# A change to a kernel

A Trainium2 kernel in raw Bass. Each change is traced through the code before it is run; then its result is given, and at the end why.

## The inputs

From the reference program:

~~~python
kernel_name = 'mk_decoder_postln_d2_seqx_r8_2d2056'
~~~

The reference program's inputs, by name, type and shape:

~~~text
x: float32 [2, 512, 128]
ctx_768: float32 [2, 77, 96]
mask_BxS_bf1: bool [2, 512]
mask_BxS2_bf1: bool [2, 77]
L0_attn_w_attn: float32 [128, 384]
L0_attn_w_proj: float32 [128, 128]
L0_xattn_Wq: float32 [128, 128]
L0_xattn_Wk: float32 [96, 128]
L0_xattn_Wv: float32 [96, 128]
L0_xattn_W_film_in: float32 [128, 256]
L0_xattn_b_film_in: float32 [256]
L0_xattn_W_film_out: float32 [128, 256]
L0_xattn_b_film_out: float32 [256]
L0_xattn_g_norm_in: float32 [128]
L0_xattn_b_norm_in: float32 [128]
L0_xattn_g_norm_out: float32 [128]
L0_xattn_b_norm_out: float32 [128]
L0_xattn_g_ffn: float32 [128]
L0_xattn_b_ffn: float32 [128]
L0_xattn_W1: float32 [128, 512]
L0_xattn_b1: float32 [512]
L0_xattn_W2: float32 [512, 128]
L0_xattn_b2: float32 [128]
L0_xattn_log_dt: float32 [128]
L0_xattn_A_re: float32 [128, 64]
L0_xattn_A_im: float32 [128, 64]
L0_xattn_C_re: float32 [128, 64]
L0_xattn_C_im: float32 [128, 64]
L0_xattn_D_skip: float32 [128]
L0_xattn_mod_gate: float32 []
L0_ffn_sim_matrix: float32 [128, 16]
L0_ffn_gates: float32 [16]
L0_ffn_q_proj: float32 [16, 128, 64]
L0_ffn_k_proj: float32 [16, 128, 64]
L0_ffn_v_proj: float32 [16, 128, 64]
L0_ffn_o_proj: float32 [16, 64, 128]
L1_attn_Wq: float32 [64, 128]
L1_attn_Wk: float32 [64, 128]
L1_attn_Wv: float32 [64, 128]
L1_attn_Qc: float32 [8, 64, 64]
L1_attn_Vc: float32 [8, 64, 128]
L1_attn_Wa_w: float32 [512, 128]
L1_attn_Wa_b: float32 [512]
L1_attn_Wo: float32 [128, 1024]
L1_attn_gamma: float32 [128]
L1_attn_beta: float32 [128]
L1_xattn_Wq: float32 [128, 128]
L1_xattn_bq: float32 [128]
L1_xattn_Wk: float32 [96, 128]
L1_xattn_bk: float32 [128]
L1_xattn_Wv: float32 [96, 128]
L1_xattn_bv: float32 [128]
L1_xattn_Wo: float32 [128, 128]
L1_xattn_bo: float32 [128]
L1_ffn_Wg: float32 [128, 16]
L1_ffn_W1: float32 [16, 128, 256]
L1_ffn_b1: float32 [16, 256]
L1_ffn_W11: float32 [16, 128, 256]
L1_ffn_b11: float32 [16, 256]
L1_ffn_W2: float32 [16, 256, 128]
L1_ffn_b2: float32 [16, 128]
L1_ffn_Ws1: float32 [128, 512]
L1_ffn_bs1: float32 [512]
L1_ffn_Ws11: float32 [128, 512]
L1_ffn_bs11: float32 [512]
L1_ffn_Ws2: float32 [512, 128]
L1_ffn_bs2: float32 [128]
~~~

## The kernel

This version passes the check below. Parts that the changes do not touch are left out, as marked.

~~~python
from contextlib import ExitStack
import numpy as np
import concourse.bass as bass
from concourse import mybir
F32 = mybir.dt.float32
BF16 = mybir.dt.bfloat16
U8 = mybir.dt.uint8
U32 = mybir.dt.uint32
ALU = mybir.AluOpType
ACT = mybir.ActivationFunctionType
AX = mybir.AxisListType
P = 128
B, T, C = 2, 512, 128
NT = B * T // P
HT = NT // B
# ... lines 16 to 54 left out
        self.core, self.uses = core, [0] * BANKS
# ... lines 56 to 104 left out
        self.core, self.at, self.end = core, at, end
# ... lines 106 to 112 left out
        self.core.tiles[name] = self(name, shape, dt)
# ... lines 114 to 116 left out
        self.core = core
# ... lines 118 to 125 left out
class Norm:
    def __init__(self, core):
        self.core = core
# ... lines 129 to 137 left out
    def dve(self, dve, step, src, dst, eps=1e-5, ready=None):
        k = self.on_dve % 2
        self.on_dve += 1
        var, root, square = self.var[:, k], self.root[:, k], self.square[:, k]
        for i in range(HT):
            step.mark(dve.bn_stats(self.stats[:, k, i], src[:, i]))
        step.wait()
        for i in range(HT):
            step.mark(dve.bn_aggr(self.mean_var[:, k, i], self.stats[:, k, i]))
        step.wait()
        dve.tensor_scalar(var, self.mean_var[:, k, :, 1], eps, None, ALU.add).then_inc(self.variance_ready, 1)
        dve.wait_ge(self.root_ready, self.on_dve)
        step(dve.tensor_tensor(square, root, root, ALU.mult))
        step(dve.scalar_tensor_tensor(square, square, -0.5, var, ALU.mult, ALU.mult))
        step(dve.scalar_tensor_tensor(root, square, 1.5, root, ALU.add, ALU.mult))
        for i in range(HT):
            ins = dve.tensor_scalar(dst[:, i], src[:, i], self.mean_var[:, k, i, 0:1], root[:, i:i + 1],
                                    ALU.subtract, ALU.mult)
            if ready is None:
                step.mark(ins)
            else:
                ins.then_inc(ready, 1)
# ... lines 160 to 162 left out
    def act(self, act, step):
# ... lines 164 to 167 left out
        act.activation(self.root[:, k], self.log[:, k], ACT.Exp, scale=-0.5).then_inc(self.root_ready, 1)
# ... lines 169 to 175 left out
    plan = [("lin", "ident", None, F32, None)]
# ... lines 177 to 192 left out
    core.ident16, core.bias16 = (core.tile(n, [P, P], BF16) for n in ("ident16", "bias16"))
    core.size = core.tile("x_size", [P, NT + NE])
    core.gates = core.nc.dram_tensor("ea_gates", [NE, B, T], F32, kind="Internal").ap()
    core.rounded, core.w_split = core.sem("ea_operands_rounded"), core.sem("ea_weights_split")
# ... lines 197 to 200 left out
    core.experts_at = core.room("experts_room", EXPERTS_ROOM, core.experts)
    core.first_at = core.room("first_room", FIRST_ROOM, core.early)
    core.first = Region(core, core.first_at, core.first_at + FIRST_ROOM)
# ... lines 204 to 208 left out
    plan = send(core, [p if p[0] == "x" else (p[0], whole(core.tiles[p[1]]), io[p[1]] if p[4] is None else p[4])
                for p in plan])
    core.to_load_first = [p for p in plan if p[0] == "ssk"]
    core.to_load = [p for p in plan if p[0] != "ssk"]
def load_waves(core, waves, experts):
    io = core.io
    core.waves_to_load = send(core, [("kernel_dft", whole(waves.resident(n, [P, LT, T])), io[n].rearrange("(l p) f -> p l f", p=P))
                for n in ("cos_lag", "sin_lag")])
    experts.resident("w_qkv", list(io["w_qkv"].shape))
    experts.resident("w_o", [P, NE // 2, P])
    core.experts_to_load = send(core, [("ea", whole(core.tiles["w_qkv"]), io["w_qkv"]),
                ("ea", whole(core.tiles["w_o"]), io["w_o"].rearrange("(j e) d c -> (e d) j c", e=2))])
def whole(tile):
    return tile[tuple(slice(None) for _ in tile.shape)]
def late(core, plan, group, name, shape=None, dt=F32, src=None):
# ... lines 224 to 227 left out
    io, plan = core.io, []
# ... lines 229 to 236 left out
    io, plan = core.io, []
# ... lines 238 to 241 left out
    core.slots = core.nc.dram_tensor("em_slots", [SLOTS * P, ROW], F32, kind="Internal").ap()
    core.results = core.nc.dram_tensor("em_results", [(2 * NT + SLOTS) * P, P], F32, kind="Internal").ap()
    core.pool_dma = [core.sem(f"em_pool_dma{n}_landed") for n in range(NT)]
# ... lines 245 to 257 left out
        core.loaded[group] = (core.sem(f"{group}_loaded"), n)
    return plan
def linear_attention(core, sb, kernel, x, out):
# ... lines 261 to 299 left out
    plan = []
# ... lines 301 to 318 left out
    def half(b):
        return slice(HT * b, HT * b + HT)
# ... lines 321 to 437 left out
    def vector(dve, step):
# ... lines 439 to 488 left out
        def norm(b):
            core.norm.dve(dve, step, out[:, half(b)], out[:, half(b)], ready=out_ready)
        return {"heads": heads, "features": features_of, "mask": mask, "carry": carry, "divide": divide, "add": add,
                "norm": norm}
# ... lines 493 to 499 left out
class StateSpaceKernel:
# ... lines 501 to 505 left out
        self.core, self.t = core, core.tiles
# ... lines 507 to 527 left out
    def half(self, n):
        return slice(n * P // 2, (n + 1) * P // 2)
# ... lines 530 to 544 left out
    def small_waves(self, act):
# ... lines 546 to 548 left out
        act.activation(small[0][:, :], self.zr[:, :], ACT.Tanh, scale=0.5).then_inc(self.tanh_ready, 1)
        act.wait_ge(self.small_fraction, 1)
        act.activation(small[2][:, :], small[1][:, :], ACT.Sin, scale=turn).then_inc(self.small_sines, 1)
        act.activation(small[3][:, :], small[1][:, :], ACT.Sin, scale=turn / 2).then_inc(self.small_sines, 1)
    def near_turns(self, act, n):
        act.wait_ge(self.turn_ready, 1)
        for b in range(LB):
            act.activation(self.wave[n][:, :, b], self.turn[:, :], ACT.Identity, scale=float(b),
                           bias=self.t["ssk_phase"][:, 1 + n:2 + n]).then_inc(self.angles, 1)
    def far_turns(self, act):
        for a in range(LA):
            act.activation(self.angle[:, :, a], self.turn[:, :], ACT.Identity, scale=float(LB * a),
# ... lines 561 to 573 left out
    def sine(self, act, which, n):
        x = self.flat(which, n)
        act.wait_ge(self.fractions, self.turn_of(which, n))
        act.activation(x, x, ACT.Sin, scale=-float(2 * np.pi)).then_inc(self.sines, 1)
    def near_sizes_of(self, act):
        act.wait_ge(self.z_ready, 1)
        for b in range(LB):
            act.activation(self.near[:, :, b], self.zr[:, :], ACT.Exp, scale=float(b)).then_inc(self.sizes, 1)
    def far_sizes_of(self, act, lags):
        act.wait_ge(self.fractions, self.turn_of("far", 1))
        for a in lags:
            act.activation(self.far[:, :, a], self.zr[:, :], ACT.Exp, scale=float(LB * a)
# ... lines 586 to 601 left out
        th, sin, half, em, cm, re, im, nr, ni, q = (self.small[n][:, :] for n in (0, 2, 3, 4, 5, 6, 7, 8, 9, 1))
# ... lines 603 to 637 left out
            for n, weight in enumerate((self.small[5], self.small[4])):
                w = self.wave[n][:, d]
                step.mark(pool.tensor_tensor(w, w, spread(weight[:, d], 2, shape), ALU.mult))
        step.wait()
        for d in parts:
            w = [x[:, d] for x in self.wave]
            step.mark(pool.tensor_tensor(w[0], w[0], w[1], ALU.add))
        step.wait()
        pool.wait_ge(self.sizes, LB)
        for d in parts:
            pool.tensor_tensor(self.near[:, d], self.wave[0][:, d], self.near[:, d], ALU.mult).then_inc(self.near_done, 1)
    def far_product(self, dve, n):
        dve.wait_ge(self.sines, self.turn_of("far", n))
        dve.wait_ge(self.sizes, LB + LA)
        far = self.far[:, self.half(n)]
        dve.tensor_tensor(far, self.angle[:, self.half(n)], far, ALU.mult).then_inc(self.far_done, 1)
    def multiply(self, pe, slot):
        slot.claim(pe)
        pe.wait_ge(self.near_done, 4)
        pe.wait_ge(self.far_done, 2)
        for d in range(P // 4):
            for j in range(4):
                ins = pe.matmul(slot.ps[32 * j:32 * j + LA, d * LB:(d + 1) * LB], self.far[:, 32 * j + d],
                                self.near[:, 32 * j + d], start=True, stop=True, skip_group_check=True)
        ins.then_inc(slot.filled, 1)
    def turn_lags(self, sp, slot, lags):
        slot.taken(sp)
        for j in range(4):
            sp.dma_start(self.scratch[:, 32 * j:32 * j + 32].rearrange("(a b) d -> a b d", b=LB),
                         lags[32 * j:32 * j + 32]).then_inc(self.taps_out, 16)
        sp.wait_ge(self.taps_out, 64)
        sp.dma_start(self.t["taps"][:, :, :], self.scratch.rearrange("(l p) d -> p l d", p=P)
                     ).then_inc(self.taps_in, 16)
        sp.wait_ge(self.taps_in, 16)
def cross_attention_ssm(core, x, x_ready, out):
    nc = core.nc
    t = core.tiles
    H = 4
    sb, late = core.first, core.tail
    def sem(name):
        return core.sem("xa_" + name)
    ident = t["ident"]
    rows = {n: t["rows"][:, a:b] for n, (a, b) in core.rows.items()}
    bias = {n: t["cols"][:, a:b] for n, (a, b) in core.cols.items()}
    xT = sb("xa_xT", [P, HT, P])
    qT = sb("xa_qT", [P, HT, P])
    k_wide = sb("xa_k_wide", [P, B, H, G])
    v = sb("xa_v", [G, B, P])
    mask_bias = sb("xa_mask_bias", [P, B, G])
    text_weight = sb("xa_text_weight", [P, NT])
    ones = sb("xa_ones", [1, P])
    score = sb("xa_score", [P, 2, H, G])
    left = sb("xa_left", [P, 2, H, G])
    top = sb("xa_top", [P, 2, 4, H, 8])
    prob = sb("xa_prob", [P, 2, H, G])
    total = sb("xa_total", [P, 2, H])
    mean = sb("xa_mean", [P, NT, G])
    u = sb("xa_u", [P, NT, P])
    film_const = sb("xa_film_const", [P, 2, 2, P])
    norm_cols = sb("xa_norm_cols", [P, 2])
    b1 = sb("xa_b1_moved", [P, 4])
    for name in ("taps", "kernel_re", "kernel_im"):
        late.resident(name, [P, LT, P])
    meanT = late("xa_meanT", [G, NT, P])
    cT = late("xa_cT", [P, NT, P])
    film = late("xa_film", [P, NT, 4, P])
    part = [late(f"xa_part{n}", [P, LT, P]) for n in range(4)]
    yr, yi = part[0], part[2]
    xt = late("xa_xt", [P, NT, P])
    lags = late("xa_lags", [P, LB, HD2])
    h = late("xa_h", [P, NT, P])
    hT = late("xa_hT", [P, NT, P])
    x_bias = late("xa_x_bias", [P, NT, P])
    w1 = late("xa_w1_scaled", [P, 4 * P])
    up = t["far"][:, :, :].rearrange("p a b -> p (a b)").rearrange("p (j g t) -> p j g t", j=4, g=NT)
    plan = ["keys", "values", "consts", "xT0", "q0"] + [f"s{g}" for g in range(HT)]
    plan += ["xT1", "q1"] + [f"s{g}" for g in range(HT, NT)]
    ring = core.ring.plan(plan, range(6))
    work = {b: {"mean": [f"meanT{b}"], "film": [f"c{b}"] + [f"film{g}" for g in range(HT * b, HT * b + HT)],
                "forth": [f"xr{b}", f"xi{b}"], "back": [f"y{b}"],
# ... lines 718 to 726 stand in the diff
    selected, shifted = sem("selected"), sem("shifted")
    exps = sem("exps")
    mean_ready = sem("mean_ready")
    weighed, total_ready = sem("weighed"), sem("total_ready")
    w1_ready = sem("w1_ready")
    carried_ready = sem("carried_ready")
    normed = sem("normed")
    u_ready = sem("u_ready")
    x_bias_ready = sem("x_bias_ready")
    skip_ready = sem("skip_ready")
    part_ready, y_ready = sem("part_ready"), sem("y_ready")
    biased = sem("biased")
    xt_ready = sem("xt_ready")
    h_ready = sem("h_ready")
    def half(b):
        return slice(HT * b, HT * b + HT)
    def filmed(eng, b):
        for g in range(HT * b, HT * b + HT):
            ring[f"film{g}"].taken(eng)
    keep_busy = KeepBusy(core, 7)
    def sync(sp):
        core.kernel.turn_lags(sp, ring["taps"], lags)
    def tensor(pe):
        def consts():
            core.wait_loaded(pe, "xa")
            s = ring["keys"]
            s.claim(pe)
            pe.matmul(s.ps[:, 0:B * G], t["xa_wk"][:, :], t["ctxT"][:, :, :], start=True,
                      stop=True).then_inc(s.filled, 1)
            s = ring["values"]
            s.claim(pe)
            for b in range(B):
                ins = pe.matmul(s.ps[0:G, b * P:(b + 1) * P], t["ctxT"][:, b], t["xa_wv"][:, :], start=True,
                                stop=True)
            ins.then_inc(s.filled, 1)
            pe.wait_ge(ones_ready, 1)
            s = ring["consts"]
            s.claim(pe)
            pe.matmul(s.ps[:, :], ones[:, :], t["film_bias"][:, :], start=True, stop=True).then_inc(s.filled, 1)
        def queries(b):
            pe.wait_ge(x_ready, HT * (b + 1))
            s = ring[f"xT{b}"]
            s.claim(pe)
            for i in range(HT):
                ins = pe.transpose(s.ps[:, i * P:(i + 1) * P], x[:, HT * b + i], ident[:, :])
            ins.then_inc(s.filled, 1)
            s.taken(pe)
            s = ring[f"q{b}"]
            s.claim(pe)
            pe.matmul(s.ps[:, :], t["xa_wq"][:, :], xT[:, :], start=True, stop=True).then_inc(s.filled, 1)
        def score(g):
            ring[f"q{g // HT}"].taken(pe)
            if g == 0:
                ring["keys"].taken(pe)
                pe.wait_ge(consts_ready, 1)
            s = ring[f"s{g}"]
            s.claim(pe)
            pe.matmul(s.ps[:, 0:H * G], qT[:, g % HT], k_wide[:, g // HT], start=True,
                      stop=True).then_inc(s.filled, 1)
        def columns_of():
            s = ring["norm_cols"]
            s.claim(pe)
            for n, name in enumerate(("g_ffn", "b_ffn")):
                ins = pe.matmul(s.ps[:, n:n + 1], rows[name][0:1, :], ones[:, 0:1], start=True, stop=True,
                                skip_group_check=True)
            ins.then_inc(s.filled, 1)
            s.taken(pe)
            s = ring["b1"]
            s.claim(pe)
            for j in range(4):
                ins = pe.matmul(s.ps[:, j:j + 1], t["xa_w1"][:, j * P:(j + 1) * P], norm_cols[:, 1:2], start=True,
                                stop=True, skip_group_check=True)
            ins.then_inc(s.filled, 1)
        def kernel_of():
            core.wait_loaded(pe, "kernel_dft")
            pe.wait_ge(core.kernel.taps_in, 16)
            for name, w in (("kernel_re", t["cos_lag"]), ("kernel_im", t["sin_lag"])):
                s = ring[name]
                s.claim(pe)
                for f in range(LT):
                    for l in range(LT):
                        ins = pe.matmul(s.ps[:, f * P:(f + 1) * P], w[:, l, f * P:(f + 1) * P], t["taps"][:, l],
# ... lines 809 to 852 left out
        def up_of(b):
            pe.wait_ge(h_ready, HT * (b + 1))
# ... lines 855 to 877 left out
        return {"consts": consts, "queries": queries, "score": score, "taps": lambda: core.kernel.multiply(pe, ring["taps"]),
                "columns": columns_of, "kernel": kernel_of, "mean": mean_of, "film": film_of, "forth": forth,
                "back": back, "up": up_of, "down": down, "busy": lambda: keep_busy(pe, x, 8)}
    def scalar(act, step):
# ... lines 882 to 890 left out
        def exp(g):
# ... lines 892 to 898 left out
        def gelu(b):
            if b == 0:
                ring["b1"].taken(act)
            for j in range(4):
                s = ring[f"up{b}{j}"]
                s.ready(act)
                act.activation(up[:, j, half(b)], s.ps[:, :].rearrange("p (i t) -> p i t", i=HT), ACT.Gelu,
                               bias=b1[:, j:j + 1]).then_inc(s.drained, 1)
        def taps():
            move("taps", lags[:, :, :], lambda s: s.ps[:, :].rearrange("p (d b) -> p b d", b=LB))
        def columns_of():
            move("norm_cols", norm_cols[:, :], lambda s: s.ps[:, 0:2])
            ring["norm_cols"].taken(act)
            act.mul(w1[:, :], t["xa_w1"][:, :], norm_cols[:, 0:1]).then_inc(w1_ready, 1)
        def kernel_of():
            for name in ("kernel_re", "kernel_im"):
# ... lines 915 to 924 left out
        return {"values": values, "queries": queries, "exp": exp, "context": context, "turned": turned, "gelu": gelu,
                "taps": taps, "columns": columns_of, "kernel": kernel_of, "round": round_experts}
    def gpsimd(pool, step):
# ... lines 928 to 945 left out
        def scale(b):
            hb = half(b)
            filmed(pool, b)
            pool.wait_ge(normed, b + 1)
            step(pool.tensor_tensor(u[:, hb], u[:, hb], film[:, hb, 0], ALU.mult))
            pool.tensor_tensor(u[:, hb], u[:, hb], film[:, hb, 1], ALU.add).then_inc(u_ready, 1)
        def skip(b):
            hb = half(b)
            pool.wait_ge(u_ready, b + 1)
            pool.tensor_tensor(xt[:, hb], u[:, hb], spread(rows["d_skip"], 1, [P, HT, P]),
                               ALU.mult).then_inc(skip_ready, 1)
            filmed(pool, b)
            pool.tensor_tensor(film[:, hb, 3], film[:, hb, 3], x[:, hb], ALU.add).then_inc(carried_ready, 1)
        def add_bias(b):
# ... lines 960 to 962 left out
            pool.tensor_tensor(u[:, half(b)], xt[:, half(b)], spread(rows["xa_b2"], 1, [P, HT, P]),
# ... lines 964 to 972 left out
        return {"shift": shift, "weigh": weigh, "average": average, "scale": scale, "skip": skip, "bias": move_bias,
                "add_bias": add_bias, "split": split_experts}
    def vector(dve, step):
        def norm_in(b):
            dve.wait_ge(x_ready, HT * (b + 1))
            core.norm.dve(dve, step, x[:, half(b)], u[:, half(b)])
            step.wait()
            step(dve.tensor_tensor(u[:, half(b)], u[:, half(b)], spread(rows["g_in"], 1, [P, HT, P]),
                                   ALU.mult))
            dve.tensor_tensor(u[:, half(b)], u[:, half(b)], spread(rows["b_in"], 1, [P, HT, P]),
                              ALU.add).then_inc(normed, 1)
        def select(g):
            k = g % 2
            s = ring[f"s{g}"]
            s.ready(dve)
            if g >= 2:
                dve.wait_ge(shifted, g - 1)
            dve.tensor_tensor(score[:, k], s.ps[:, 0:H * G].rearrange("p (h g) -> p h g", h=H),
                              spread(mask_bias[:, g // HT], 1, [P, H, G]), ALU.add).then_inc(s.drained, 1)
            s.taken(dve)
            for r in range(K_TOP // 8):
                src = left if r else score
                for hh in range(H):
                    if r:
                        dve.wait_ge(step.sem, step.n - (H - 1))
                    step.mark(dve.max(top[:, k, r, hh], src[:, k, hh]))
                for hh in range(H):
                    dve.wait_ge(step.sem, step.n - (H - 1))
                    ins = dve.match_replace(left[:, k, hh], top[:, k, r, hh], src[:, k, hh], SELECTED)
                    if r == K_TOP // 8 - 1 and hh == H - 1:
                        dve.wait_ge(step.sem, step.n)
                        ins.then_inc(selected, 1)
                    else:
                        step.mark(ins)
        def invert(g):
            k = g % 2
            dve.wait_ge(weighed, g + 1)
            if g >= 2:
                dve.wait_ge(mean_ready, g - 1)
            step(dve.tensor_reduce(total[:, k], prob[:, k], AX.X, ALU.add))
            step(dve.reciprocal(total[:, k], total[:, k]))
            dve.tensor_scalar(total[:, k], total[:, k], text_weight[:, g:g + 1], None,
                              ALU.mult).then_inc(total_ready, 1)
        def film_of(b):
            for g in range(HT * b, HT * b + HT):
                s = ring[f"film{g}"]
                s.ready(dve)
                dve.scalar_tensor_tensor(film[:, g].rearrange("p k c -> p (k c)"), s.ps[:, :],
                                         rows["mod_gate"],
                                         film_const[:, :, :, :].rearrange("p o k c -> p (o k c)"),
                                         ALU.mult, ALU.add).then_inc(s.drained, 1)
        def scale(b):
            hb = half(b)
            filmed(dve, b)
            dve.wait_ge(normed, b + 1)
            step(dve.tensor_tensor(u[:, hb], u[:, hb], film[:, hb, 0], ALU.mult))
            dve.tensor_tensor(u[:, hb], u[:, hb], film[:, hb, 1], ALU.add).then_inc(u_ready, 1)
        def multiply(b):
            kr, ki = t["kernel_re"], t["kernel_im"]
            if b == 0:
                ring["kernel_re"].taken(dve)
                ring["kernel_im"].taken(dve)
            xr, xi = ring[f"xr{b}"], ring[f"xi{b}"]
            xr.ready(dve)
            xi.ready(dve)
            if b:
                ring[f"y{b - 1}"].ready(dve)
            for n, (a, kk, sig) in enumerate(((xr, kr, part_ready), (xi, ki, part_ready),
                                              (xr, ki, xr.drained), (xi, kr, xi.drained))):
                dve.tensor_tensor(part[n][:, :], a.ps[:, :].rearrange("p (f d) -> p f d", f=LT),
                                  kk[:, :, :], ALU.mult).then_inc(sig, 1)
        def combine(b):
            dve.wait_ge(part_ready, 2 * b + 2)
            dve.tensor_tensor(yr[:, :], part[0][:, :], part[1][:, :], ALU.subtract).then_inc(y_ready, 1)
            ring[f"xr{b}"].taken(dve)
            ring[f"xi{b}"].taken(dve)
            dve.tensor_tensor(yi[:, :], part[2][:, :], part[3][:, :], ALU.add).then_inc(y_ready, 1)
            dve.wait_ge(y_ready, 2 * b + 2)
        def modulate(b):
            hb = half(b)
            s = ring[f"y{b}"]
            s.ready(dve)
            dve.wait_ge(skip_ready, b + 1)
            dve.tensor_tensor(xt[:, hb], s.ps[:, :].rearrange("p (i d) -> p i d", i=HT), xt[:, hb],
                              ALU.add).then_inc(s.drained, 1)
            s.taken(dve)
            step(dve.tensor_tensor(xt[:, hb], xt[:, hb], film[:, hb, 2], ALU.mult))
# ... lines 1060 to 1066 stand in the diff
            s.ready(dve)
            dve.wait_ge(biased, b + 1)
            dve.tensor_tensor(xt[:, hb], s.ps[:, :].rearrange("p (i c) -> p i c", i=HT), u[:, hb],
                              ALU.add).then_inc(s.drained, 1)
            s.taken(dve)
            core.norm.dve(dve, step, xt[:, hb], xt[:, hb])
            step.wait()
            step(dve.tensor_tensor(xt[:, hb], xt[:, hb], spread(rows["g_out"], 1, [P, HT, P]), ALU.mult))
            dve.wait_ge(x_bias_ready, b + 1)
            step(dve.tensor_tensor(xt[:, hb], xt[:, hb], x_bias[:, hb], ALU.add))
            core.norm.dve(dve, step, xt[:, hb], out[:, hb])
            if b < B - 1:
                var, root = core.norm.last()
                step(dve.tensor_tensor(core.size[:, hb], var, root, ALU.mult))
                step.mark(dve.scalar_tensor_tensor(core.size[:, hb], core.size[:, hb], float(C), root, ALU.mult,
                                                   ALU.mult))
        def setup():
            core.wait_loaded(dve, "xa")
            s = ring["keys"]
            s.ready(dve)
            for b in range(B):
                dve.tensor_tensor(k_wide[:, b], spread(s.ps[:, b * G:(b + 1) * G], 1, [P, H, G]),
                                  spread(t["head4_of"][:, :], 2, [P, H, G]), ALU.mult
                                  ).then_inc(consts_ready if b else s.drained, 1)
            step(dve.tensor_copy(mask_bias[:, :, :], t["mask_ctx"][:, :, :]))
            step.mark(dve.tensor_scalar(mask_bias[:, :, :], mask_bias[:, :, :], 1.0, -VERY_LOW, ALU.subtract,
                                        ALU.mult))
            step(dve.tensor_copy(text_weight[:, :], t["mask_text"][:, :]))
            step.mark(dve.tensor_scalar(text_weight[:, :], text_weight[:, :], 1.0 / H, None, ALU.mult))
            step.mark(dve.memset(total[:, :, :], 0.0))
            s = ring["consts"]
            s.ready(dve)
            const = s.ps[:, :].rearrange("p (o k c) -> p o k c", o=2, k=2)
            step.mark(dve.tensor_scalar(film_const[:, :, 0], const[:, :, 0], rows["mod_gate"], 1.0, ALU.mult,
                                        ALU.add))
            dve.tensor_scalar(film_const[:, :, 1], const[:, :, 1], rows["mod_gate"], None, ALU.mult
                              ).then_inc(s.drained, 1)
            s.taken(dve)
            step.wait()
        def move_b1():
            s = ring["b1"]
            s.ready(dve)
            dve.tensor_tensor(b1[:, :], s.ps[:, 0:4], bias["xa_b1"], ALU.add).then_inc(s.drained, 1)
        def begin():
# ... lines 1111 to 1117 stand in the diff
    lin_at = core.first.end - LIN_ROOM
    core.tail = Region(core, lin_at, core.first.end)
    experts = Region(core, core.experts_at, core.experts_at + EXPERTS_ROOM)
    kernel = core.kernel = StateSpaceKernel(core, experts)
    waves = Region(core, core.experts_at, core.experts_at + 2 * LT * T * 4)
    load_waves(core, waves, Region(core, waves.end, waves.end + 2 * LT * T * 4))
    high_and_low = Region(core, core.experts_at, waves.end)
    core.w_high, core.w_low = (high_and_low(f"w_qkv_{n}", [P, NE // 2, 3 * HD], F32R) for n in ("high", "low"))
    lin = linear_attention(core, Region(core, lin_at, core.first.end), kernel, x, mid)
    ssm = cross_attention_ssm(core, mid, lin["ready"], out)
    assert core.first.at <= lin_at
    with nc.Block() as block:
        @block.sync
        def _(sp):
            core.issue_loads(sp)
            sp.wait_ge(kernel.near_done, 4)
            for group, dst, src in core.waves_to_load:
                sp.dma_start(dst, src).then_inc(core.loaded[group][0], 16)
            ssm["sync"](sp)
            sp.wait_ge(kernel.far_done, 2)
            for group, dst, src in core.experts_to_load:
                sp.dma_start(dst, src).then_inc(core.loaded[group][0], 16)
        @block.tensor
        def _(pe):
            one, two = lin["tensor"](pe), ssm["tensor"](pe)
            for stage, g in lin["order"]():
                one[stage](g)
            two["consts"]()
            two["queries"](0)
            for g in range(HT):
                two["score"](g)
            two["queries"](1)
# ... lines 1150 to 1159 stand in the diff
            two["back"](0)
            two["mean"](1)
            two["film"](1)
            two["up"](0)
            two["forth"](1)
            two["down"](0)
            two["back"](1)
            two["up"](1)
            two["down"](1)
            two["busy"]()
        @block.scalar
        def _(act):
            step = core.steps(act, "act")
            one, two = lin["scalar"](act), ssm["scalar"](act, step)
            kernel.issue_loads(act)
            load_exp_and_log(act)
            kernel.rates(act)
            kernel.small_waves(act)
            one["features"](0)
            one["features"](1)
            for n in range(2):
                kernel.near_turns(act, n)
                kernel.wholes(act, "near", n)
            kernel.far_turns(act)
            for n in range(2):
                kernel.wholes(act, "far", n)
            kernel.near_sizes_of(act)
            core.norm.act(act, step)
            kernel.load_waves(act)
            for which in ("near", "far"):
                for n in range(2):
                    kernel.sine(act, which, n)
            load_exp_and_log(act)
            kernel.far_sizes_of(act, range(0, LA // 2))
            core.norm.act(act, step)
            kernel.far_sizes_of(act, range(LA // 2, LA))
            core.norm.act(act, step)
            two["values"]()
            two["queries"](0)
            two["exp"](0)
            two["queries"](1)
            two["taps"]()
            two["columns"]()
# ... lines 1203 to 1213 stand in the diff
            two["context"](1)
            two["turned"](0)
            two["gelu"](0)
            load_exp_and_log(act)
            core.norm.act(act, step)
            two["turned"](1)
            core.norm.act(act, step)
            two["gelu"](1)
            load_exp_and_log(act)
            for _ in range(2 * B - 1):
                core.norm.act(act, step)
            core.keep("act", step)
        @block.gpsimd
        def _(pool):
            step = core.steps(pool, "pool")
            one, two = lin["gpsimd"](pool), ssm["gpsimd"](pool, step)
            kernel.constants(pool)
            one["pads"]()
            for g in range(NT):
                one["strips"](g)
            kernel.near_product(pool, step)
# ... lines 1235 to 1246 stand in the diff
            two["add_bias"](0)
            for n in range(3):
                two["split"](n)
            two["add_bias"](1)
            core.keep("pool", step)
        @block.vector
        def _(dve):
            step = core.steps(dve, "dve")
            one, two = lin["vector"](dve, step), ssm["vector"](dve, step)
            kernel.turns(dve, step)
            one["heads"]()
            kernel.steps_to_weights(dve, step)
            one["features"](0)
            one["mask"](0)
            kernel.weights(dve, step)
            one["features"](1)
            two["begin"]()
            for g in range(NT):
                one["carry"](g)
                if g + 1 < NT:
                    one["mask"](g + 1)
                one["divide"](g)
                if g in (1, 2):
                    kernel.fraction(dve, "near", g - 1)
                elif g in (4, 5):
                    kernel.fraction(dve, "far", g - 4)
                if g:
                    one["add"](g - 1)
                if g == 5:
                    one["norm"](0)
            one["add"](NT - 1)
            one["norm"](1)
            two["setup"]()
            two["norm_in"](0)
            for n in range(2):
                kernel.far_product(dve, n)
# ... lines 1283 to 1289 stand in the diff
            two["invert"](2)
# ... lines 1291 to 1296 stand in the diff
            two["select"](6)
            two["invert"](5)
            two["multiply"](0)
            two["combine"](0)
            two["select"](7)
# ... lines 1302 to 1312 stand in the diff
            core.keep("dve", step)
NE, HD = 16, 64
def expert_attention(core, x, out):
    nc = core.nc
    t = core.tiles
    with ExitStack() as ctx:
        def sb(name, shape, dt=F32):
            return core.tile("ea_" + name, shape, dt, ctx)
        def sem(name):
            return ctx.enter_context(nc.semaphore("ea_" + name))
        ident = t["ident"]
        rows = {n: t["rows"][:, a:b] for n, (a, b) in core.rows.items()}
        QKV, PAIRS = 3 * HD, NE // 2
        xT = sb("xT", [P, NT, P])
        x_high, x_low = sb("x_high", [P, NT, P], F32R), sb("x_low", [P, NT, P], F32R)
        w_high = [sb("w_high", [P, NE // 2, QKV], F32R), core.w_high]
        w_low = [sb("w_low", [P, NE // 2, QKV], F32R), core.w_low]
        ident16, bias16 = core.ident16, core.bias16
        sim_square = sb("sim_square", [P, NE])
        ones = sb("ones", [P, P])
        size = core.size
        size_log = sb("size_log", [P, NT + NE])
        unit = sb("unit", [P, NT + NE])
        spare = sb("spare", [P, NT + NE])
        scale = sb("scale", [P, NT, NE])
        sigma = sb("sigma", [P, NE])
        logit = sb("logit", [P, NT, NE])
        gate = sb("gate", [P, NT, NE])
        rest = sb("rest", [P, NT, NE])
        chosen = sb("chosen", [P, NT, NE])
        second = sb("second", [P, NT, NE])
        best = sb("best", [P, NT, 8])
        few = sb("few", [P, NT])
        most = sb("most", [P, NT])
        gateT = sb("gateT", [NE, B, T])
        wide = sb("wide", [P, PAIRS, B, T])
        acc = sb("acc", [P, 2, QKV])
        qkv_rows = sb("qkv_rows", [P, 2, QKV])
        scaled_rows = sb("scaled_rows", [P, 2, NE // 2, QKV])
        qT, kT = sb("qT", [HD, NT, P]), sb("kT", [HD, NT, P])
        v2 = sb("v2", [P, NT, 2, HD])
        top = sb("top", [P, NT])
        total = sb("total", [P, NT])
        prob = sb("prob", [P, 2, HT * P])
        probT = sb("probT", [P, 2, HT, P])
        attT = sb("attT", [P, NT, P])
        NX = PAIRS
        mixed = sb("mixed", [P, NX, HT, P])
        res = sb("res", [P, NT, P])
        ring = core.ring.plan(["xT0", "size", "xT1", "logit"], range(4, BANKS))
        ring.update(core.ring.plan([f"unit{g}_{j}" for g in range(NT) for j in range(PAIRS)], range(4)))
        plan = []
        for g in range(NT + 1):
            plan += [f"att{g - 3}"] if g >= 3 else []
            plan += [f"s{g - 2}", f"pT{g - 2}"] if g >= 2 else []
            plan += [f"qkT{g - 1}"] if g >= 1 else []
        plan += [f"att{NT - 2}", f"s{NT - 1}", f"pT{NT - 1}", f"att{NT - 1}"]
        ring.update(core.ring.plan(plan, (4, 5, 6)))
        ring.update(core.ring.plan(["gateT0", "gateT1", "out0"], (7,)))
        ring.update(core.ring.plan(["out1"], (3,)))
        squares = sem("squares")
        exps, gating = sem("exps"), sem("gating")
        x_moved = sem("x_moved")
        lowered, gates_spread = sem("lowered"), sem("gates_spread")
        scaled, summed = sem("scaled"), sem("summed")
        v_ready, q_ready = sem("v_ready"), sem("q_ready")
        max_ready = sem("max_ready")
        weighed, mixed_used = sem("weighed"), sem("mixed_used")
        def half(b):
            return slice(HT * b, HT * b + HT)
        keep_busy = KeepBusy(core, 4)
        with nc.Block() as block:
            @block.sync
            def _(sp):
                core.issue_loads(sp)
                for b in range(B):
                    ring[f"gateT{b}"].taken(sp)
                sp.dma_start(core.gates[:, :, :], gateT[:, :, :]).then_inc(gates_spread, 16)
                sp.wait_ge(gates_spread, 16)
                for b in range(B):
# ... lines 1393 to 1520 left out
            def _(act):
                step = core.steps(act, "act")
                act.activation(sigma[:, :], rows["gates"], ACT.Exp, scale=-1.0).then_inc(exps, 1)
# ... lines 1524 to 1531 left out
                def scale_pair(g, j):
                    s = ring[f"unit{g}_{j}"]
                    s.ready(act)
                    for n in range(2):
                        e = 2 * j + n
                        ins = act.activation(scaled_rows[:, g % 2, j - 1 + n], s.ps[:, n * QKV:(n + 1) * QKV], ACT.Copy,
                                             scale=gate[:, g, e:e + 1])
# ... lines 1539 to 1559 left out
                step(act.activation(size_log[:, :], size[:, :], ACT.Ln, scale=float(2 ** 40)))
                act.activation(unit[:, :], size_log[:, :], ACT.Exp, scale=-0.5).then_inc(exps, 1)
# ... lines 1562 to 1592 left out
                for b in range(B):
                    core.norm.act(act, step)
# ... lines 1595 to 1613 left out
            def _(dve):
# ... lines 1615 to 1619 left out
                var, root = core.norm.last()
# ... lines 1621 to 1647 left out
                step(dve.tensor_tensor(scale[:, :], spread(unit[:, 0:NT], 2, cube), spread(unit[:, NT:], 1, cube),
# ... lines 1649 to 1653 left out
                dve.tensor_tensor(lg, s.ps[:, 0:NT * NE].rearrange("p (i e) -> p i e", i=NT), scale[:, :],
# ... lines 1655 to 1723 left out
                def finish(b):
# ... lines 1725 to 1736 left out
                    core.norm.dve(dve, step, res[:, half(b)], out[:, half(b)])
# ... lines 1738 to 1767 left out
                finish(0)
                finish(1)
# ... lines 1770 to 1772 left out
NP = NH // 2
# ... lines 1774 to 1776 left out
BEFORE, WHOLE, AFTER, OWN, NSC = 0, NB, NB + 1, 2 * NB + 1, 3 * NB + 1
def gated_attention(core, x, out):
    nc = core.nc
    t = core.tiles
    with ExitStack() as ctx:
# ... lines 1782 to 1806 left out
        scale_log, scale = two("scale_log", NP, NSC), sb("scale", [P, 3, NP, NSC])
# ... lines 1808 to 1815 left out
        plan = ["vw"]
# ... lines 1817 to 1847 left out
        def half(b):
            return slice(HT * b, HT * b + HT)
# ... lines 1850 to 1856 left out
        with nc.Block() as block:
# ... lines 1858 to 1986 left out
            def _(act):
# ... lines 1988 to 1994 left out
                for b in range(B):
                    core.norm.act(act, step)
# ... lines 1997 to 2011 left out
                def roots(b):
                    ring[f"ksize_{b}"].taken(act)
                    step(act.activation(k_root[:, half(b)], k_size[:, half(b)], ACT.Ln, scale=float(2 ** 40)))
                    act.activation(k_root[:, half(b)], k_root[:, half(b)], ACT.Exp, scale=-0.5
                                   ).then_inc(k_root_ready, 1)
                def front(g):
# ... lines 2018 to 2022 left out
                    for p in range(NP):
                        act.activation(soft[:, k, p], s.ps[:, p * P:(p + 1) * P], ACT.Exp, scale=-1.0,
# ... lines 2025 to 2036 left out
                def decays(g):
# ... lines 2038 to 2042 left out
                    for dst, src, sign in ((q_mid, to_mid, 1.0), (k_mid, to_mid, -1.0), (q_in, cum, 1.0)):
                        act.activation(dst[:, k], src[:, k], ACT.Exp, scale=sign).then_inc(exps, 1)
                    act.wait_ge(logs_ready, 2 * g + 1)
                    act.activation(k_in[:, k], to_end[:, k], ACT.Exp, scale=-1.0).then_inc(exps, 1)
# ... lines 2047 to 2049 left out
                    act.activation(scale[:, g % 3], scale_log[:, k], ACT.Exp).then_inc(exps, 1)
# ... lines 2051 to 2085 left out
                for g in range(NT):
# ... lines 2087 to 2095 left out
                    if g in (HT + 1, NT - 1):
                        core.norm.act(act, step)
# ... lines 2098 to 2129 left out
            def _(dve):
                step = core.steps(dve, "dve")
                core.wait_loaded(dve, "ga")
                for b in range(B):
                    hb = half(b)
                    core.norm.dve(dve, step, x[:, hb], xn[:, hb])
                    step.wait()
                    step(dve.tensor_tensor(xn[:, hb], xn[:, hb], spread(rows["gamma"], 1, [P, HT, P]), ALU.mult))
                    dve.tensor_tensor(xn[:, hb], xn[:, hb], spread(rows["beta"], 1, [P, HT, P]),
                                      ALU.add).then_inc(xn_ready, 1)
                for b in range(B):
                    hb = half(b)
                    ring[f"k{b}"].taken(dve)
                    dve.tensor_tensor(k_square[:, hb], kT[:, hb], kT[:, hb], ALU.mult).then_inc(square_ready, 1)
                def size(b):
                    hb = half(b)
                    s = ring[f"ksize_{b}"]
                    s.ready(dve)
                    dve.tensor_scalar(k_size[:, hb], s.ps[:, :].rearrange("p (i c) -> p i c", i=HT), 1e-24, None,
                                      ALU.max).then_inc(s.drained, 1)
                def unit(b):
                    hb = half(b)
                    dve.wait_ge(k_root_ready, b + 1)
                    dve.scalar_tensor_tensor(kT[:, hb], k_root[:, hb], float(2 ** 20), kT[:, hb], ALU.mult,
# ... lines 2154 to 2172 left out
                def decay(g):
# ... lines 2174 to 2186 left out
                    sc = scale[:, g % 3]
# ... lines 2188 to 2197 left out
                def decay_all(g):
# ... lines 2199 to 2201 left out
                    dve.tensor_tensor(blocks(q_all[:, k]), blocks(q_in[:, k]),
                                      spread(scale[:, g % 3, :, BEFORE:BEFORE + NB], 3, [P, NP, NB, BLK]),
# ... lines 2204 to 2214 left out
                def back(g):
# ... lines 2216 to 2225 left out
                    for p in range(NP):
# ... lines 2227 to 2229 left out
                        else:
                            ins = dve.scalar_tensor_tensor(new[:, p], old[:, p], scale[:, g % 3, p, WHOLE:WHOLE + 1],
# ... lines 2232 to 2254 left out
                for g in range(NT):
# ... lines 2256 to 2268 left out
                    if g in (HT + 1, NT - 1):
                        hb = half(g // (NT - 1))
                        core.norm.dve(dve, step, res[:, hb], out[:, hb])
                step.wait()
                core.keep("dve", step)
def cross_attention(core, x, out):
# ... lines 2275 to 2281 left out
    with ExitStack() as ctx:
# ... lines 2283 to 2314 left out
        plan = ["keys", "values", "xT0", "q0", "bias", "xT1", "q1"]
# ... lines 2316 to 2318 left out
        core.slots_cleared = core.sem("slots_cleared")
# ... lines 2320 to 2326 left out
        def half(b):
            return slice(HT * b, HT * b + HT)
# ... lines 2329 to 2333 left out
        with nc.Block() as block:
# ... lines 2335 to 2342 left out
            def _(pe):
# ... lines 2344 to 2407 left out
                pe.transpose(s.ps[0:4 * NU, 0:P], t["cols"][:, core.cols["b1"][0]:core.cols["bs11"][1]],
# ... lines 2409 to 2415 left out
            def _(act):
# ... lines 2417 to 2426 left out
                def exp(g):
# ... lines 2428 to 2436 left out
                for g in range(2):
                    exp(g)
                turn(0)
                exp(2)
                for g in range(NT):
                    if g + 1 < NT:
                        turn(g + 1)
                    if g + 3 < NT:
                        exp(g + 3)
                    if g == HT:
                        core.norm.act(act, step)
                core.norm.act(act, step)
# ... lines 2449 to 2474 left out
            def _(dve):
# ... lines 2476 to 2517 left out
                def add(g):
# ... lines 2519 to 2521 left out
                    if g % HT == HT - 1:
                        s.taken(dve)
                        hb = half(g // HT)
                        core.norm.dve(dve, step, res[:, hb], out[:, hb])
# ... lines 2526 to 2553 left out
def expert_mlp(core, x, out):
    nc = core.nc
    t = core.tiles
    with ExitStack() as ctx:
# ... lines 2558 to 2563 left out
        b_gate = t["cols"][:, core.cols["b1"][0]:core.cols["bs1"][1]]
# ... lines 2565 to 2608 left out
        plan = []
# ... lines 2610 to 2634 left out
        def half(b):
            return slice(HT * b, HT * b + HT)
# ... lines 2637 to 2648 left out
        with nc.Block() as block:
# ... lines 2650 to 2781 left out
            def _(act):
# ... lines 2783 to 2834 left out
                for k in range(2):
                    for i in range(HT, NT):
                        act.activation(y_back[:, i, k], y_back[:, i, k], ACT.Copy,
                                       scale=share[:, k, i:i + 1]).then_inc(weighed, 1)
                for _ in range(B):
                    core.norm.act(act, step)
# ... lines 2841 to 2872 left out
            def _(dve):
# ... lines 2874 to 3010 left out
                core.norm.dve(dve, step, acc[:, half(0)], out[:, half(0)], ready=out_ready)
# ... lines 3012 to 3014 left out
                core.norm.dve(dve, step, acc[:, half(1)], out[:, half(1)], ready=out_ready)
# ... lines 3016 to 3023 left out
COLS = [("xa_b1", "L0_xattn_b1"), ("wa_b", "L1_attn_Wa_b"), ("bq", "L1_xattn_bq"), ("bk", "L1_xattn_bk"),
        ("b1", "L1_ffn_b1"), ("bs1", "L1_ffn_bs1"), ("b11", "L1_ffn_b11"), ("bs11", "L1_ffn_bs11")]
ROW_SIZE = {"mod_gate": 1, "gates": 16}
COL_SIZE = {"xa_b1": 4, "wa_b": 4, "b1": 32, "b11": 32, "bs1": 4, "bs11": 4}
# ... lines 3028 to 3033 left out
def program(nc, io, out):
    with ExitStack() as ctx:
        core = Core(nc, ctx, io)
        core.result, core.stored = out, core.sem("stored")
        core.norm = Norm(core)
        core.rows, core.cols = places(ROWS, ROW_SIZE, P), places(COLS, COL_SIZE, 1)
        x = [core.tile(f"x{n}", [P, NT, P]) for n in range(2)]
        core.experts = ctx.enter_context(ExitStack())
        core.early = ctx.enter_context(ExitStack())
# ... lines 3043 to 3045 left out
        core.late = ctx.enter_context(ExitStack())
# ... lines 3047 to 3116 left out
def kernel(**inputs):
# ... lines 3118 to 3129 left out
~~~

## The check

Each version is built for the chip and then run in the instruction-level simulator with its race detector on. The run must end, and the outputs must be finite and agree with the reference within bounds. A version can fail by a data race, a semaphore race, a deadlock, NaN or inf, wrong values, a read of memory that it has not written, or a refusal by the build. The simulator fills memory that was never written with NaN and refuses most reads of bytes that still belong to an earlier tile.

## Change 1, to the kernel above

~~~diff
--- before.py
+++ after.py
@@ -718,9 +718,10 @@
                 "up": [f"hT{b}"] + [f"up{b}{j}" for j in range(4)], "down": [f"down{b}"]} for b in range(B)}
     order = [("mean", 0), ("film", 0), ("forth", 0), ("back", 0), ("mean", 1), ("film", 1), ("up", 0), ("forth", 1),
              ("down", 0), ("back", 1), ("up", 1), ("down", 1)]
-    plan = ["taps", "norm_cols", "b1", "kernel_re", "kernel_im"]
+    plan = ["taps", "norm_cols", "b1"]
     for stage, b in order[:2]:
         plan += work[b][stage]
+    plan += ["kernel_re", "kernel_im"]
     ring.update(core.ring.plan(plan, (6, 7)))
     ring.update(core.ring.plan([n for stage, b in order[2:] for n in work[b][stage]], (3, 4, 5, 6, 0, 1, 2, 7)))
     consts_ready, ones_ready = sem("consts_ready"), sem("ones_ready")
@@ -1060,7 +1061,8 @@
             dve.wait_ge(carried_ready, b + 1)
             dve.tensor_tensor(xt[:, hb], xt[:, hb], film[:, hb, 3], ALU.add).then_inc(xt_ready, 1)
             dve.wait_ge(xt_ready, b + 1)
-            core.norm.dve(dve, step, xt[:, hb], h[:, hb], ready=h_ready)
+        def norm_ff(b):
+            core.norm.dve(dve, step, xt[:, half(b)], h[:, half(b)], ready=h_ready)
         def finish(b):
             hb = half(b)
             s = ring[f"down{b}"]
@@ -1111,7 +1113,7 @@
             dve.memset(ones[:, :], 1.0).then_inc(ones_ready, 1)
         return {"begin": begin, "setup": setup, "norm_in": norm_in, "select": select, "invert": invert, "b1": move_b1,
                 "film": film_of, "scale": scale, "multiply": multiply, "combine": combine, "modulate": modulate,
-                "finish": finish}
+                "norm_ff": norm_ff, "finish": finish}
     return {"sync": sync, "tensor": tensor, "scalar": scalar, "gpsimd": gpsimd, "vector": vector}
 def first_layers(core, x, mid, out):
     nc = core.nc
@@ -1150,10 +1152,10 @@
             two["taps"]()
             two["columns"]()
             two["score"](4)
-            two["kernel"]()
             two["mean"](0)
             two["film"](0)
             two["score"](5)
+            two["kernel"]()
             two["score"](6)
             two["forth"](0)
             two["score"](7)
@@ -1203,11 +1205,12 @@
             two["exp"](1)
             two["exp"](2)
             two["exp"](3)
-            two["kernel"]()
             core.norm.act(act, step)
             two["context"](0)
-            for g in range(4, 7):
-                two["exp"](g)
+            two["exp"](4)
+            two["kernel"]()
+            two["exp"](5)
+            two["exp"](6)
             two["round"]()
             two["exp"](7)
             core.norm.act(act, step)
@@ -1235,12 +1238,12 @@
             two["shift"](0)
             for g in range(NT):
                 two["weigh"](g)
+                if g == HT:
+                    two["scale"](0)
+                    two["skip"](0)
                 if g + 1 < NT:
                     two["shift"](g + 1)
                 two["average"](g)
-                if g == 4:
-                    two["scale"](0)
-                    two["skip"](0)
             two["skip"](1)
             for b in range(B):
                 two["bias"](b)
@@ -1283,7 +1286,6 @@
             two["select"](0)
             two["select"](1)
             two["invert"](0)
-            two["b1"]()
             two["select"](2)
             two["invert"](1)
             two["select"](3)
@@ -1291,6 +1293,7 @@
             two["norm_in"](1)
             two["invert"](3)
             two["select"](4)
+            two["b1"]()
             two["film"](0)
             two["select"](5)
             two["invert"](4)
@@ -1302,11 +1305,13 @@
             two["invert"](6)
             two["modulate"](0)
             two["invert"](7)
+            two["norm_ff"](0)
             two["film"](1)
             two["scale"](1)
             two["multiply"](1)
             two["combine"](1)
             two["modulate"](1)
+            two["norm_ff"](1)
             two["finish"](0)
             two["finish"](1)
             step.wait()
~~~

### Trace

1. The diff, hunk by hunk.
 - Ring plan for banks (6,7): `kernel_re`, `kernel_im` move behind meanT0, c0, film0..film3.
 - `modulate` loses its last line. The new `norm_ff(b)` holds it (xt, h, `h_ready`).
 - The returned dict gains `"norm_ff"`.
 - PE: `two["kernel"]()` moves from before `mean(0)` to after `score(5)`.
 - ACT: `kernel` moves from before a `norm.act` to between `exp(4)` and `exp(5)`.
 - Pool: `scale(0)`, `skip(0)` move from after `average(4)` to after `weigh(4)`, before `shift(5)`.
 - DVE: `b1` moves from after `invert(0)` to after `select(4)`.
 - DVE: `norm_ff(0)` is called after `invert(7)`, `norm_ff(1)` after `modulate(1)`.

2. Bank assignment, assuming the rotation that the plan arguments print (the Ring body is left out). New: taps 6, norm_cols 7, b1 6, meanT0 7, c0 6, film0 7, film1 6, film2 7, film3 6, kernel_re 7, kernel_im 6. Two names were moved, so parity is kept. The PE visits them as `taps`, `columns` (norm_cols, b1), `mean(0)`, `film(0)`, `kernel`, with score(4) and score(5) in banks 5 and 0. Claim order therefore equals plan order on both banks. The next plan starts xr0 3, xi0 4, y0 5, meanT1 6. meanT1 now follows kernel_im, and film6 on bank 7 follows kernel_re; both are drained by ACT. The PE issues kernel before `forth(0)` and `mean(1)`, so these claims also come in order.

3. Does b1's late drain block the PE? c0 takes bank 6 after b1, whose drain is `dve.tensor_tensor(b1[:, :], s.ps[:, 0:4], ...).then_inc(s.drained, 1)`, now behind `select(4)`. Ahead of it on DVE are select(2), select(3), norm_in(1), invert(3), select(4). select(4) needs `ring["s4"]`, and `two["score"](4)` stands before `two["mean"](0)` on the PE. It also waits `shifted` >= 3, which is shift(2) on Pool. norm_in(1) waits for a root, and the ACT `norm.act` stands before `context(0)`. invert(3) waits `weighed` >= 4, which needs exp(3), also before `context(0)`. Nothing ahead of b1 needs c0, so this edge has no cycle.

4. mean(0) wants the averages 0..3. Pool at g=3 issues weigh(3), shift(4), average(3). shift(4) wants the fifth `selected`, hence select(4), which does not wait on mean. average(3) wants invert(3), ahead of select(4) on DVE. The PE then reaches c0 and DVE reaches b1. ACT sits in `context(0)`, which moves results of mean(0); its root for norm_in(1) has already been given. The chain runs through.

5. film(0): DVE runs it after b1 and waits film0..film3 from the PE, which follow c0 and context(0). Banks 7 and 6 alternate, each freed by `then_inc(s.drained, 1)` in the same DVE loop. Then PE score(5) claims bank 0, last used by s1, long drained. select(5) follows film(0) on DVE; it needs s5 and `shifted` >= 4, which is shift(3).

6. Pool at g=4: weigh(4) needs exp(4), which follows context(0) and precedes kernel on ACT. scale(0) then runs `filmed(pool, 0)`, satisfied by DVE film(0), and `normed` >= 1 from norm_in(0). skip(0) waits `u_ready` >= 1 from scale. After that come shift(5) (select(5)) and average(4), whose invert(4) waits `weighed` >= 5, already raised by weigh(4). Could DVE want shift(5) sooner? The first direct wait on it is select(7), `shifted` >= 6; invert(5), ahead of that, needs it through weigh(5) and exp(5). Both stand behind film(0) on DVE. No loop is formed.

7. kernel on ACT now stands before exp(5). It waits for the PE's kernel_re and kernel_im. Those need banks 7 and 6 free of film2 and film3 (DVE film(0)), `kernel_dft` loaded, and `taps_in` 16, which sync raises after ACT's earlier `taps`. None needs exp(5). exp(5) then feeds weigh(5) and invert(5). multiply(0) waits `ring["kernel_re"].taken(dve)` and the PE's forth(0). forth(0) follows score(6), with banks 3 and 4 left by xT1 and q1. `u_ready` comes from the moved scale(0). select(7) needs score(7), after forth(0) on the PE; forth(0) needs no select(7). This closes.

8. Is cos_lag still intact at the later kernel matmul? `high_and_low` overlays the waves region with w_high/w_low. ACT `round` still follows kernel, exp(5), exp(6), and its predecessor kernel waited for both PE results, which are the last reads of cos_lag and sin_lag in kernel. Pool `split` is far later. The body of round is left out, but its order behind the kernel drain is printed. kernel_re, kernel_im and taps are separate `late.resident` tiles from cT, film and xt, so writing film and cT before kernel_re overwrites nothing of it.

9. Earlier `skip(0)` writes xt and film[...,3]. Could a reader of the former bytes remain? xt lies in the tail over linear-attention space. skip waits, through u_ready and normed, on norm_in(0), which waits x_ready from that layer's norm; film in the same region was already written by DVE film(0) before. DVE modulate still waits `skip_ready` and `carried_ready`. scale(0) itself waits `step(...)` between its two writes of u. The step calls add completed marks and complete waits, so the printed waits do not weaken; bodies of shift, weigh and average are left out.

10. norm_ff: xt is complete at `dve.wait_ge(xt_ready, b + 1)`, left in modulate; invert(7) writes only total. The norm order on DVE is norm_in(1), ff 0, ff 1, finish norms, unchanged, so `k = self.on_dve % 2` and root counts match ACT. ACT issues exp(7) and then `norm.act`; invert(7), now ahead of ff 0, needs exp(7), weigh(7) and, for average(6), invert(6), which precedes it. ACT does not need ff 0's variance before exp(7). The `h_ready` increments remain HT per half, in order. `norm_ff` is defined in the vector scope and is in the dict.

11. select's waits `step.n - (H - 1)` count marks of its own max and match_replace run. move_b1 makes no step mark, so removing it after invert(0) shifts no count. gelu still waits `ring["b1"].taken(act)`, reached after b1's drain. No engine gains a new kind of operand; the moved kernel evacuation stays on ACT, and Pool's moved operands are SBUF tiles, consistent with the Trainium skill's PSUM page that bars GpSimd from PSUM.

12. Weighing: no fault was found. The riskiest new dependence is c0 in bank 6 behind the late b1 drain, which is closed by `two["score"](4)` standing before `two["mean"](0)` and by the `norm.act` standing before `context(0)`. Next is the later read of cos_lag, closed by kernel before round on ACT. The hidden ring and step bodies leave a small risk. The forecast is a pass.

Verdict before the run: it passes the check (chance of passing: 88 in 100).

### Result

The version passed the check.

## Why change 1 passed

A near version deadlocked:

~~~text
DeadlockException: Deadlock detected!
simulate(): machine quiescent with 22 timeline(s) still parked — deadlock:
  core 0 I-1366: parked on SemWait { wait: SyncWait { sync_type: semaphore, id: 106, ant_name: Some("bank6_filled"), wait_mode: sem_ge_imm, wait_value: Some(11), wait_reg: None }, receive_overhead_ns: 8 }
  core 0 I-1544: parked on SemWait { wait: SyncWait { sync_type: semaphore, id: 165, ant_name: Some("xa_exps"), wait_mode: sem_ge_imm, wait_value: Some(5), wait_reg: None }, receive_overhead_ns: 35 }
[cut]
~~~

From that version to this one:

~~~diff
--- before.py
+++ after.py
@@ -1294,6 +1294,6 @@
             two["invert"](3)
             two["select"](4)
+            two["b1"]()
             two["film"](0)
-            two["b1"]()
             two["select"](5)
             two["invert"](4)
~~~

The weak point is bank 6. By the rotation of `core.ring.plan(plan, (6, 7))`, `b1` takes bank 6, and the next name there is `c0`, which the PE must produce before film0. So `c0` cannot be claimed until DVE drains `b1`, and `film_of(0)` begins with `s.ready(dve)` on film0. The line that keeps it right is `two["b1"]()` standing before `two["film"](0)` on the in-order DVE queue. Everything ahead of it, up to `select(4)`, needs neither `c0` nor a film bank.

The near version put `two["film"](0)` first. DVE then waits for film0, the PE waits for bank 6, and the drain that would free it sits behind the DVE wait.

The message fits. I-1366, parked on `bank6_filled` >= 11, is likely ACT in `context(0)` waiting for `c0`. I-1544, parked on `xa_exps` >= 5, is likely Pool's `weigh(4)`, because `two["exp"](4)` follows `two["context"](0)`. The message names no engines, part of it is cut, and the count 11 includes uses that are left out. The rule, one bank's next claim after its previous drain, is read from the plan and the `claim` calls and fits the message; the ring's body is not printed.

The trace in hindsight. The forecast was right. Step 3 decided it, with "Nothing ahead of b1 needs c0"; step 5 adds that film(0) runs after b1. Step 3's list of what stands ahead of `b1` leaves out invert(1) and invert(2), which by their printed waits need no `c0` either.

Step 12 credits `score(4)` before `mean(0)` and the `norm.act` before `context(0)`. Both matter, but the near run shows that `b1` before `film(0)` is needed as well.

Step 2 assumed the rotation. Steps 3 to 7 rest in part on the left-out bodies of exp, context, shift, weigh, average, mean and film; step 8 rests on the left-out `round` and ACT `kernel_of`. The pass settles in the simulator the doubts about those waits and about the later read of `cos_lag`. No chip run is given.

To carry over. When a PSUM drain is moved later on an in-order queue, find the next tile in that bank and check that no wait ahead of the drain on that queue depends on that tile, even through another engine.
